# A change to a kernel

A Trainium2 kernel in raw Bass. Each change is traced through the code before it is run; then its result is given, and at the end why.

## The inputs

From the reference program:

~~~python
kernel_name = 'mk_rec_standalone_d1_rec_r8_585824'
_drawn_inputs = setup_inputs
def setup_inputs(seed: int=0):
    np.random.seed(seed)
    _w = jnp.asarray
    def _rec_inputs():
        import jax
        import jax.numpy as jnp
        _rk = jax.random.key(seed)
        r_x = -0.000154596 + 0.999967 * jax.random.normal(jax.random.fold_in(_rk, 1), (2048, 64, 128), jnp.float32)
        return r_x
    r_x = _rec_inputs()
    def _L0_rec_setup():
        import jax, jax.numpy as jnp
        import numpy as np
        B, F, E = (2048, 64, 128)
        ATT_D, HEADS = (32, 4)
        def _split_heads(t):
            b, f, _ = t.shape
            return t.reshape(b, f, HEADS, ATT_D).transpose(2, 0, 1, 3)
        key = jax.random.key(seed)
        k0, k1, k2, k3, k4 = jax.random.split(key, 5)
        return {'x': jax.random.normal(k0, (B, F, E), dtype=jnp.float32), 'W_query': jax.random.normal(k1, (E, ATT_D * HEADS), dtype=jnp.float32) * 0.05, 'W_key': jax.random.normal(k2, (E, ATT_D * HEADS), dtype=jnp.float32) * 0.05, 'W_value': jax.random.normal(k3, (E, ATT_D * HEADS), dtype=jnp.float32) * 0.05, 'W_res': jax.random.normal(k4, (E, ATT_D * HEADS), dtype=jnp.float32) * 0.05}
    _L0_rec_all = _L0_rec_setup()
    _L0_rec_in = {k: v for k, v in _L0_rec_all.items() if k in ('W_query', 'W_key', 'W_value', 'W_res')}
    del _L0_rec_all
    return {'r_x': r_x, 'L0_rec_W_query': _L0_rec_in['W_query'], 'L0_rec_W_key': _L0_rec_in['W_key'], 'L0_rec_W_value': _L0_rec_in['W_value'], 'L0_rec_W_res': _L0_rec_in['W_res']}
def setup_inputs(seed=0):
    import zlib
    import numpy as np
    out = dict(_drawn_inputs(seed))
    spreads = {}
    factors = {}
    for name, (base, spread) in spreads.items():
        noise = np.random.default_rng([zlib.crc32(name.encode()), seed]).standard_normal(out[name].shape)
        drawn = base * np.exp(spread * noise) if base else spread * noise
        out[name] = jnp.asarray(drawn.astype(out[name].dtype))
    for name, factor in factors.items():
        out[name] = (out[name] * factor).astype(out[name].dtype)
    return out
~~~

## The kernel

This version passes the check below.

~~~python
from contextlib import ExitStack
import concourse.bass as bass
from concourse import mybir
F32 = mybir.dt.float32
F32R = mybir.dt.float32r
ALU = mybir.AluOpType
ACT = mybir.ActivationFunctionType
AX_X = mybir.AxisListType.X
P = 128
HEADS = 4
D = 32
F = 64
BLK = 32
PAIRS = 2
SEQS = 2
TILES = 4
HALF = 2
BANK = 512
TOK = TILES * P
HTOK = HALF * P
VW = D + 1
O_AT = TILES * F
RING = 4
def attention_program(nc, x, w_query, w_key, w_value, w_res, out):
    B, _, E = x.shape
    COLS = HEADS * D
    assert E == P and COLS == P and x.shape[1] == F and F * SEQS == P
    N = B // (SEQS * TILES)
    assert N * SEQS * TILES == B and N % RING == 0 and N > 2 * RING
    x_blocks = x.rearrange("(n u s) (g t) (b i) -> n b t (u s g) i", u=TILES, s=SEQS, t=BLK, i=BLK)
    out_bodies = out.rearrange("(n u s) f e -> n (s f) u e", u=TILES, s=SEQS)
    with ExitStack() as ctx:
        def sb(name, shape, dt=F32):
            return ctx.enter_context(nc.sbuf_tensor(name, shape, dt))
        def banks(name, n=1):
            return ctx.enter_context(nc.psum_tensor(name, [P, n * BANK], F32))
        def sem(name):
            return ctx.enter_context(nc.semaphore(name))
        ident = sb("ident", [P, P])
        w_raw = sb("w_raw", [P, 4, COLS])
        w_hi = sb("w_hi", [P, 4, COLS], F32R)
        w_lo = sb("w_lo", [P, 4, COLS], F32R)
        x_in = sb("x_in", [P, 2, TOK])
        x_t = sb("x_t", [P, TOK])
        x_hi = [sb(f"x_hi{n}", [P, TOK], F32R) for n in range(RING)]
        x_lo = [sb(f"x_lo{n}", [P, TOK], F32R) for n in range(RING)]
        y = sb("y", [P, 2, TILES, COLS])
        qk = sb("qk", [P, 2, 2, HTOK])
        vr = [sb(f"vr{n}", [P, 2, 4, HALF, PAIRS, VW]) for n in range(RING)]
        v_diag = [sb(f"v_diag{n}", [P, SEQS, 2, HALF, PAIRS, 2, VW]) for n in range(2)]
        row_max = sb("row_max", [P, HEADS * TILES])
        shifted = sb("shifted", [P, TILES, HEADS, F])
        probs = sb("probs", [P, TILES, HEADS, F])
        probs_t = sb("probs_t", [P, 2, HALF * PAIRS, P])
        inv_sum = sb("inv_sum", [P, TILES, HEADS])
        attn = sb("attn", [P, 2, TILES, HEADS, D])
        ps_so = banks("ps_so", HEADS)
        ps_qk, ps_vr, ps_pt = banks("ps_qk"), banks("ps_vr"), banks("ps_pt")
        w_loaded = sem("w_loaded")
        x_loaded = [sem(f"x_loaded{n}") for n in range(2)]
        y_stored = [sem(f"y_stored{n}") for n in range(2)]
        ident_zero, ident_ready = sem("ident_zero"), sem("ident_ready")
        ones_ready, diag_zero = sem("ones_ready"), sem("diag_zero")
        whi_ready, wlo_ready = sem("whi_ready"), sem("wlo_ready")
        xt_done, xhi_ready, xlo_ready = sem("xt_done"), sem("xhi_ready"), sem("xlo_ready")
        s_done, max_ready, shifted_ready, probs_ready = sem("s_done"), sem("max_ready"), sem("shifted_ready"), sem("probs_ready")
        v_moved = sem("v_moved")
        o_done, inv_ready, attn_ready, y_ready = sem("o_done"), sem("inv_ready"), sem("attn_ready"), sem("y_ready")
        qk_done, qk_ready = sem("qk_done"), sem("qk_ready")
        vr_done, vr_ready = sem("vr_done"), sem("vr_ready")
        pt_done, pt_ready, sum_ready = sem("pt_done"), sem("pt_ready"), sem("sum_ready")
        block = ctx.enter_context(nc.Block())
        def run(step):
            for i in range(N + 4):
                step(i, i % RING)
        def run_looped(engine, step):
            for i in range(RING):
                step(i, i)
            with engine.Fori(1, N // RING - 1) as ring:
                for n in range(RING):
                    step(ring * RING + n, n)
            for i in range(N - RING, N + 2):
                step(i, i % RING)
        def has(i):
            return not isinstance(i, int) or 0 <= i < N
        def halves(i, a):
            return i * 2 + a + 1
        def dma_count(i, n, each):
            return (i - n % 2) * (8 * each) + 16 * each
        @block.sync
        def _(sp):
            def load(i, n):
                for b in range(E // BLK):
                    sp.dma_start(x_in[b * BLK:(b + 1) * BLK, n % 2].rearrange("t (c i) -> t c i", i=BLK),
                                 x_blocks[i, b]).then_inc(x_loaded[n % 2], 16)
            def step(i, n):
                if has(i + 4):
                    sp.wait_ge(xt_done, i + 3)
                    load(i + 4, n)
                if has(i - 4):
                    sp.wait_ge(y_ready, i - 3)
                    sp.dma_start(out_bodies[i - 4], y[:, n % 2]).then_inc(y_stored[n % 2], 16)
            for i in range(4):
                if i >= 2:
                    sp.wait_ge(xt_done, i - 1)
                load(i, i)
            run(step)
            for n in range(2):
                sp.wait_ge(y_stored[n], 8 * N)
        @block.gpsimd
        def _(pool):
            def step(i, n):
                if has(i - 3):
                    pool.wait_ge(attn_ready, i - 2)
                    if has(i - 5):
                        pool.wait_ge(y_stored[(n + 1) % 2], dma_count(i - 5, n + 1, 1))
                    for a in range(2):
                        nc.gpsimd.tensor_tensor(
                            y[:, (n + 1) % 2, a * HALF:(a + 1) * HALF].rearrange("k t (p j d) -> k j (t p) d", j=2, d=D),
                            attn[:, (n + 1) % 2, a * HALF:(a + 1) * HALF].rearrange("k t (p j) d -> k j (t p) d", j=2),
                            vr[(n + 1) % RING][:, a, 2:4, :, :, 0:D].rearrange("k j t p d -> k j (t p) d"),
                            ALU.add).then_inc(sum_ready, 1)
                if has(i):
                    pool.wait_ge(vr_ready, halves(i, 1))
                    if has(i - 2):
                        pool.wait_ge(o_done, i - 1)
                    if has(i - 3):
                        pool.wait_ge(sum_ready, halves(i - 3, 1))
                    for j in range(2):
                        for m, seq in enumerate((1 - j, j)):
                            nc.gpsimd.tensor_copy(
                                v_diag[n % 2][j * F:(j + 1) * F, seq, :, :, :, j].rearrange("k a t p d -> k a (t p) d"),
                                vr[n][seq * F:(seq + 1) * F, :, j].rearrange("k a t p d -> k a (t p) d"),
                            ).then_inc(v_moved, 1)
                            if m == 0 or j == 1:
                                pool.wait_ge(v_moved, i * 4 + j * 2 + m + 1)
            nc.gpsimd.memset(ident[:, :], 0.0).then_inc(ident_zero, 1)
            for n in range(RING):
                last = nc.gpsimd.memset(vr[n][:, :, :, :, :, :], 1.0)
            last.then_inc(ones_ready, 1)
            for n in range(2):
                last = nc.gpsimd.memset(v_diag[n][:, :, :, :, :, :, :], 0.0)
            last.then_inc(diag_zero, 1)
            pool.wait_ge(diag_zero, 1)
            pool.wait_ge(ident_zero, 1)
            nc.gpsimd.affine_select(out=ident[:, :], in_=ident[:, :], compare_op=ALU.not_equal, fill=1.0, base=0,
                                    pattern=[[-1, P]], channel_multiplier=1).then_inc(ident_ready, 1)
            run(step)
        @block.tensor
        def _(pe):
            def project_qk(i, n, a):
                pe.wait_ge(xlo_ready, i + 1)
                if a == 1 or has(i - 1):
                    pe.wait_ge(qk_ready, halves(i, a) - 1)
                tok = slice(a * HTOK, (a + 1) * HTOK)
                for w in range(2):
                    ps = ps_qk[:, w * HTOK:(w + 1) * HTOK]
                    nc.tensor.matmul(ps, w_hi[:, w, :], x_hi[n][:, tok], start=True, stop=False)
                    nc.tensor.matmul(ps, w_lo[:, w, :], x_hi[n][:, tok], start=False, stop=False)
                    last = nc.tensor.matmul(ps, w_hi[:, w, :], x_lo[n][:, tok], start=False, stop=True)
                last.then_inc(qk_done, 1)
            def project_vr(i, n, a):
                if a == 1 or has(i - 1):
                    pe.wait_ge(vr_ready, halves(i, a) - 1)
                w_vr_hi = w_hi[:, 2:4, :].rearrange("p w c -> p (w c)")
                w_vr_lo = w_lo[:, 2:4, :].rearrange("p w c -> p (w c)")
                for t in range(HALF):
                    ps = ps_vr[:, t * 2 * COLS:(t + 1) * 2 * COLS]
                    tok = slice((a * HALF + t) * P, (a * HALF + t + 1) * P)
                    nc.tensor.matmul(ps, x_hi[n][:, tok], w_vr_hi, start=True, stop=False)
                    nc.tensor.matmul(ps, x_hi[n][:, tok], w_vr_lo, start=False, stop=False)
                    last = nc.tensor.matmul(ps, x_lo[n][:, tok], w_vr_hi, start=False, stop=True)
                last.then_inc(vr_done, 1)
            def score(i, a):
                for u in range(a * HALF, (a + 1) * HALF):
                    for s in range(SEQS):
                        for h in range(HEADS):
                            b = u % HALF * SEQS + s
                            rows, at = slice(h * D, (h + 1) * D), h * BANK + u * F
                            last = nc.tensor.matmul(
                                ps_so[s * F:(s + 1) * F, at:at + F], qk[rows, a, 0, b * F:(b + 1) * F],
                                qk[rows, a, 1, b * F:(b + 1) * F], start=True, stop=True)
                return last
            def transpose_probs(i, a):
                if a == 1 or has(i - 1):
                    pe.wait_ge(pt_ready, halves(i, a) - 1)
                for t in range(HALF):
                    for p in range(PAIRS):
                        c, pair = t * PAIRS + p, probs[:, a * HALF + t, p * 2:p * 2 + 2, :].rearrange("q j f -> q (j f)")
                        last = nc.tensor.transpose(ps_pt[:, c * P:(c + 1) * P], pair, ident[:, :])
                last.then_inc(pt_done, 1)
            def weigh_values(i, n):
                for a in range(2):
                    for t in range(HALF):
                        for p in range(PAIRS):
                            for s in range(SEQS):
                                at = (a * HALF + t) * BANK + O_AT + p * 2 * VW
                                last = nc.tensor.matmul(
                                    ps_so[s * F:(s + 1) * F, at:at + 2 * VW],
                                    probs_t[:, a, t * PAIRS + p, s * F:(s + 1) * F],
                                    v_diag[n % 2][:, s, a, t, p].rearrange("k j d -> k (j d)"), start=True, stop=True)
                last.then_inc(o_done, 1)
            def step(i, n):
                if has(i):
                    if has(i - 1):
                        pe.wait_ge(shifted_ready, i)
                    if has(i - 3):
                        pe.wait_ge(attn_ready, i - 2)
                    pe.wait_ge(qk_ready, halves(i, 0))
                    score(i, 0)
                if has(i - 2):
                    pe.wait_ge(pt_ready, halves(i - 2, 1))
                    pe.wait_ge(v_moved, (i - 2) * 4 + 4)
                    if not has(i):
                        pe.wait_ge(shifted_ready, N)
                        pe.wait_ge(attn_ready, i - 2)
                    weigh_values(i - 2, n)
                if has(i):
                    pe.wait_ge(qk_ready, halves(i, 1))
                    score(i, 1).then_inc(s_done, 1)
                if has(i - 1):
                    pe.wait_ge(probs_ready, i)
                    transpose_probs(i - 1, 0)
                if has(i + 1):
                    project_qk(i + 1, (n + 1) % RING, 0)
                if has(i):
                    project_vr(i, n, 0)
                if has(i - 1):
                    transpose_probs(i - 1, 1)
                if has(i + 1):
                    project_qk(i + 1, (n + 1) % RING, 1)
                if has(i):
                    project_vr(i, n, 1)
            pe.wait_ge(ident_ready, 1)
            pe.wait_ge(wlo_ready, 1)
            project_qk(0, 0, 0)
            project_qk(0, 0, 1)
            run_looped(pe, step)
        @block.scalar
        def _(act):
            def copy_qk(i, a):
                act.wait_ge(qk_done, halves(i, a))
                if has(i - 1):
                    act.wait_ge(s_done, i)
                nc.scalar.copy(qk[:, a].rearrange("p w t -> p (w t)"), ps_qk[:, :]).then_inc(qk_ready, 1)
            def copy_vr(i, n, a):
                act.wait_ge(vr_done, halves(i, a))
                if has(i - 4):
                    act.wait_ge(v_moved, (i - 4) * 4 + 4)
                    act.wait_ge(sum_ready, halves(i - 4, a))
                nc.scalar.copy(
                    vr[n][:, a, :, :, :, 0:D],
                    ps_vr[:, :].rearrange("k (t j p d) -> k j t p d", t=HALF, j=4, p=PAIRS)).then_inc(vr_ready, 1)
            def clip(i, n):
                act.wait_ge(sum_ready, halves(i, 1))
                nc.scalar.activation(y[:, n].rearrange("k t c -> k (t c)"), y[:, n].rearrange("k t c -> k (t c)"),
                                     ACT.Relu).then_inc(y_ready, 1)
            def copy_pt(i, a):
                act.wait_ge(pt_done, halves(i, a))
                if has(i - 1):
                    act.wait_ge(o_done, i)
                nc.scalar.copy(probs_t[:, a].rearrange("p c q -> p (c q)"), ps_pt[:, :]).then_inc(pt_ready, 1)
            def step(i, n):
                if has(i - 4):
                    clip(i - 4, n % 2)
                if has(i - 1):
                    copy_pt(i - 1, 0)
                if has(i + 1):
                    copy_qk(i + 1, 0)
                if has(i):
                    copy_vr(i, n, 0)
                if has(i - 1):
                    copy_pt(i - 1, 1)
                if has(i + 1):
                    copy_qk(i + 1, 1)
                if has(i):
                    act.wait_ge(shifted_ready, i + 1)
                    if has(i - 1):
                        act.wait_ge(pt_done, halves(i - 1, 1))
                    nc.scalar.activation(probs[:, :].rearrange("q u h f -> q (u h f)"),
                                         shifted[:, :].rearrange("q u h f -> q (u h f)"),
                                         ACT.Exp).then_inc(probs_ready, 1)
                    copy_vr(i, n, 1)
            for w, weight in enumerate((w_query, w_key)):
                act.dma_start(w_raw[:, w, :], weight).then_inc(w_loaded, 16)
            for w, weight in ((2, w_value), (3, w_res)):
                for j in range(2):
                    act.dma_start(w_raw[:, w, j * F:(j + 1) * F].rearrange("e (p d) -> e p d", p=PAIRS),
                                  weight.rearrange("e (p j d) -> e j p d", p=PAIRS, j=2)[:, j]).then_inc(w_loaded, 16)
            act.wait_ge(w_loaded, 96)
            nc.scalar.copy(w_hi[:, :, :], w_raw[:, :, :]).then_inc(whi_ready, 1)
            act.wait_ge(ones_ready, 1)
            copy_qk(0, 0)
            copy_qk(0, 1)
            run(step)
        @block.vector
        def _(dve):
            def split_x(i, n):
                dve.wait_ge(x_loaded[n % 2], dma_count(i, n, 4))
                if has(i - 1):
                    dve.wait_ge(xlo_ready, i)
                nc.vector.transpose(x_t[:, :], x_in[:, n % 2]).then_inc(xt_done, 1)
                dve.wait_ge(xt_done, i + 1)
                if has(i - 4):
                    dve.wait_ge(vr_done, halves(i - 4, 1))
                nc.vector.tensor_copy(x_hi[n][:, :], x_t[:, :]).then_inc(xhi_ready, 1)
                dve.wait_ge(xhi_ready, i + 1)
                nc.vector.tensor_tensor(x_lo[n][:, :], x_t[:, :], x_hi[n][:, :].bitcast(F32),
                                        ALU.subtract).then_inc(xlo_ready, 1)
            def step(i, n):
                bank = ps_so[:, :].rearrange("q (h c) -> q h c", h=HEADS)
                scores = bank[:, :, 0:O_AT].rearrange("q h (u f) -> q h u f", f=F)
                heads = bank[:, :, O_AT:O_AT + HEADS * VW].rearrange("q u (h d) -> q u h d", d=VW)
                if has(i):
                    dve.wait_ge(s_done, i + 1)
                    nc.vector.reduce_max(row_max[:, :].rearrange("q (h u) -> q h u", h=HEADS), scores,
                                         AX_X).then_inc(max_ready, 1)
                    dve.wait_ge(max_ready, i + 1)
                    if has(i - 1):
                        dve.wait_ge(probs_ready, i)
                    nc.vector.tensor_tensor(shifted[:, :].rearrange("q u h f -> q h u f"), scores,
                                            row_max[:, :].rearrange("q (h u) -> q h u", h=HEADS).unsqueeze(3)
                                            .to_broadcast([P, HEADS, TILES, F]),
                                            ALU.subtract).then_inc(shifted_ready, 1)
                if has(i - 2):
                    dve.wait_ge(o_done, i - 1)
                    nc.vector.reciprocal(inv_sum[:, :, :], heads[:, :, :, D]).then_inc(inv_ready, 1)
                    dve.wait_ge(inv_ready, i - 1)
                    if has(i - 4):
                        dve.wait_ge(sum_ready, halves(i - 4, 1))
                    nc.vector.tensor_tensor(
                        attn[:, n % 2], heads[:, :, :, 0:D],
                        inv_sum[:, :, :].unsqueeze(3).to_broadcast([P, TILES, HEADS, D]),
                        ALU.mult).then_inc(attn_ready, 1)
                if has(i + 2):
                    split_x(i + 2, (n + 2) % RING)
            dve.wait_ge(whi_ready, 1)
            nc.vector.tensor_tensor(w_lo[:, :, :], w_raw[:, :, :], w_hi[:, :, :].bitcast(F32),
                                    ALU.subtract).then_inc(wlo_ready, 1)
            split_x(0, 0)
            split_x(1, 1)
            run(step)
_INS = ["r_x", "L0_rec_W_query", "L0_rec_W_key", "L0_rec_W_value", "L0_rec_W_res"]
def kernel(**inputs):
    import numpy as _np
    import concourse.bacc as _bacc
    from concourse import mybir as _mybir
    from concourse.bass_utils import run_bass_kernel_spmd as _run
    nc = _bacc.Bacc("TRN2", target_bir_lowering=False, num_devices=1)
    arrays, args = {}, []
    for name in _INS:
        a = _np.ascontiguousarray(inputs[name])
        arrays[f"in_{name}_dram"] = a
        args.append(nc.dram_tensor(f"in_{name}_dram", a.shape, _mybir.dt.from_np(a.dtype), kind="ExternalInput").ap())
    shape = inputs["r_x"].shape
    out = nc.dram_tensor("out_0_dram", shape, _mybir.dt.float32, kind="ExternalOutput").ap()
    attention_program(nc, *args, out)
    r = _run(nc, [arrays], core_ids=[0])
    return r.results[0]["out_0_dram"]
~~~

## The check

Each version is built for the chip and then run in the instruction-level simulator with its race detector on. The run must end, and the outputs must be finite and agree with the reference within bounds. A version can fail by a data race, a semaphore race, a deadlock, NaN or inf, wrong values, a read of memory that it has not written, or a refusal by the build. The simulator fills memory that was never written with NaN and refuses most reads of bytes that still belong to an earlier tile.

## Change 1, to the kernel above

~~~diff
--- before.py
+++ after.py
@@ -19,7 +19,6 @@
 TOK = TILES * P
 HTOK = HALF * P
 VW = D + 1
-O_AT = TILES * F
 RING = 4
 def attention_program(nc, x, w_query, w_key, w_value, w_res, out):
     B, _, E = x.shape
@@ -41,32 +40,34 @@
         w_hi = sb("w_hi", [P, 4, COLS], F32R)
         w_lo = sb("w_lo", [P, 4, COLS], F32R)
         x_in = sb("x_in", [P, 2, TOK])
-        x_t = sb("x_t", [P, TOK])
+        x_t = sb("x_t", [P, 2, TOK])
         x_hi = [sb(f"x_hi{n}", [P, TOK], F32R) for n in range(RING)]
         x_lo = [sb(f"x_lo{n}", [P, TOK], F32R) for n in range(RING)]
-        y = sb("y", [P, 2, TILES, COLS])
-        qk = sb("qk", [P, 2, 2, HTOK])
+        y = sb("y", [P, RING, TILES, COLS])
+        member = sb("member", [P, 2])
+        q = sb("q", [P, TOK])
+        k_diag = sb("k_diag", [P, 2, TOK])
         vr = [sb(f"vr{n}", [P, 2, 4, HALF, PAIRS, VW]) for n in range(RING)]
-        v_diag = [sb(f"v_diag{n}", [P, SEQS, 2, HALF, PAIRS, 2, VW]) for n in range(2)]
-        row_max = sb("row_max", [P, HEADS * TILES])
-        shifted = sb("shifted", [P, TILES, HEADS, F])
-        probs = sb("probs", [P, TILES, HEADS, F])
-        probs_t = sb("probs_t", [P, 2, HALF * PAIRS, P])
-        inv_sum = sb("inv_sum", [P, TILES, HEADS])
+        v_other = [sb(f"v_other{n}", [P, 2, HALF, PAIRS, VW]) for n in range(RING)]
+        row_max = sb("row_max", [P, PAIRS * TILES * 2])
+        shifted = sb("shifted", [P, PAIRS, TILES, 2, F])
+        probs = sb("probs", [P, PAIRS, TILES, 2, F])
+        probs_t = [sb(f"probs_t{n}", [P, 2, HALF * PAIRS, P]) for n in range(2)]
+        inv_sum = sb("inv_sum", [P, 2, TILES * PAIRS])
         attn = sb("attn", [P, 2, TILES, HEADS, D])
-        ps_so = banks("ps_so", HEADS)
-        ps_qk, ps_vr, ps_pt = banks("ps_qk"), banks("ps_vr"), banks("ps_pt")
+        ps_s, ps_o = banks("ps_s", PAIRS), banks("ps_o", 2)
+        ps_q, ps_k, ps_vr, ps_pt = banks("ps_q"), banks("ps_k"), banks("ps_vr"), banks("ps_pt")
         w_loaded = sem("w_loaded")
         x_loaded = [sem(f"x_loaded{n}") for n in range(2)]
-        y_stored = [sem(f"y_stored{n}") for n in range(2)]
+        y_stored = [sem(f"y_stored{n}") for n in range(RING)]
         ident_zero, ident_ready = sem("ident_zero"), sem("ident_ready")
-        ones_ready, diag_zero = sem("ones_ready"), sem("diag_zero")
+        ones_ready, member_zero, member_ready = sem("ones_ready"), sem("member_zero"), sem("member_ready")
         whi_ready, wlo_ready = sem("whi_ready"), sem("wlo_ready")
         xt_done, xhi_ready, xlo_ready = sem("xt_done"), sem("xhi_ready"), sem("xlo_ready")
+        k_done, q_done, q_ready = sem("k_done"), sem("q_done"), sem("q_ready")
         s_done, max_ready, shifted_ready, probs_ready = sem("s_done"), sem("max_ready"), sem("shifted_ready"), sem("probs_ready")
-        v_moved = sem("v_moved")
         o_done, inv_ready, attn_ready, y_ready = sem("o_done"), sem("inv_ready"), sem("attn_ready"), sem("y_ready")
-        qk_done, qk_ready = sem("qk_done"), sem("qk_ready")
+        k_ready, v_moved = sem("k_ready"), sem("v_moved")
         vr_done, vr_ready = sem("vr_done"), sem("vr_ready")
         pt_done, pt_ready, sum_ready = sem("pt_done"), sem("pt_ready"), sem("sum_ready")
         block = ctx.enter_context(nc.Block())
@@ -79,14 +80,14 @@
             with engine.Fori(1, N // RING - 1) as ring:
                 for n in range(RING):
                     step(ring * RING + n, n)
-            for i in range(N - RING, N + 2):
+            for i in range(N - RING, N + 3):
                 step(i, i % RING)
         def has(i):
             return not isinstance(i, int) or 0 <= i < N
         def halves(i, a):
             return i * 2 + a + 1
-        def dma_count(i, n, each):
-            return (i - n % 2) * (8 * each) + 16 * each
+        def dma_count(i, n):
+            return (i - n % 2) * 32 + 64
         @block.sync
         def _(sp):
             def load(i, n):
@@ -94,71 +95,83 @@
                     sp.dma_start(x_in[b * BLK:(b + 1) * BLK, n % 2].rearrange("t (c i) -> t c i", i=BLK),
                                  x_blocks[i, b]).then_inc(x_loaded[n % 2], 16)
             def step(i, n):
-                if has(i + 4):
-                    sp.wait_ge(xt_done, i + 3)
-                    load(i + 4, n)
+                if has(i + 5):
+                    sp.wait_ge(xt_done, i + 4)
+                    load(i + 5, n + 1)
                 if has(i - 4):
                     sp.wait_ge(y_ready, i - 3)
-                    sp.dma_start(out_bodies[i - 4], y[:, n % 2]).then_inc(y_stored[n % 2], 16)
-            for i in range(4):
+                    sp.dma_start(out_bodies[i - 4], y[:, n]).then_inc(y_stored[n], 16)
+            for i in range(5):
                 if i >= 2:
                     sp.wait_ge(xt_done, i - 1)
                 load(i, i)
             run(step)
-            for n in range(2):
-                sp.wait_ge(y_stored[n], 8 * N)
+            for n in range(RING):
+                sp.wait_ge(y_stored[n], 16 * N // RING)
         @block.gpsimd
         def _(pool):
-            def step(i, n):
-                if has(i - 3):
-                    pool.wait_ge(attn_ready, i - 2)
-                    if has(i - 5):
-                        pool.wait_ge(y_stored[(n + 1) % 2], dma_count(i - 5, n + 1, 1))
-                    for a in range(2):
-                        nc.gpsimd.tensor_tensor(
-                            y[:, (n + 1) % 2, a * HALF:(a + 1) * HALF].rearrange("k t (p j d) -> k j (t p) d", j=2, d=D),
-                            attn[:, (n + 1) % 2, a * HALF:(a + 1) * HALF].rearrange("k t (p j) d -> k j (t p) d", j=2),
-                            vr[(n + 1) % RING][:, a, 2:4, :, :, 0:D].rearrange("k j t p d -> k j (t p) d"),
-                            ALU.add).then_inc(sum_ready, 1)
-                if has(i):
-                    pool.wait_ge(vr_ready, halves(i, 1))
-                    if has(i - 2):
-                        pool.wait_ge(o_done, i - 1)
-                    if has(i - 3):
-                        pool.wait_ge(sum_ready, halves(i - 3, 1))
-                    for j in range(2):
-                        for m, seq in enumerate((1 - j, j)):
-                            nc.gpsimd.tensor_copy(
-                                v_diag[n % 2][j * F:(j + 1) * F, seq, :, :, :, j].rearrange("k a t p d -> k a (t p) d"),
-                                vr[n][seq * F:(seq + 1) * F, :, j].rearrange("k a t p d -> k a (t p) d"),
-                            ).then_inc(v_moved, 1)
-                            if m == 0 or j == 1:
-                                pool.wait_ge(v_moved, i * 4 + j * 2 + m + 1)
+            def round_off(i, n):
+                pool.wait_ge(xhi_ready, i + 1)
+                if has(i - 4):
+                    pool.wait_ge(vr_done, halves(i - 4, 1))
+                nc.gpsimd.tensor_tensor(x_lo[n][:, :], x_t[:, n % 2], x_hi[n][:, :].bitcast(F32),
+                                        ALU.subtract).then_inc(xlo_ready, 1)
+            def move_v(i, n):
+                pool.wait_ge(vr_ready, halves(i, 1))
+                pool.wait_ge(xlo_ready, min(i + 4, N))
+                if has(i - 3):
+                    pool.wait_ge(sum_ready, halves(i - 3, 1))
+                if has(i - 4):
+                    pool.wait_ge(o_done, i - 3)
+                for j in range(2):
+                    nc.gpsimd.tensor_copy(
+                        v_other[n][j * F:(j + 1) * F].rearrange("k a t p d -> k a (t p d)"),
+                        vr[n][(1 - j) * F:(2 - j) * F, :, j].rearrange("k a t p d -> k a (t p d)"),
+                    ).then_inc(v_moved, 1)
+                    pool.wait_ge(v_moved, i * 2 + j + 1)
+            def add_residual(i, n):
+                pool.wait_ge(attn_ready, i + 1)
+                if has(i - 4):
+                    pool.wait_ge(y_stored[n], (i - n) // RING * 16)
+                for a in range(2):
+                    nc.gpsimd.tensor_tensor(
+                        y[:, n, a * HALF:(a + 1) * HALF].rearrange("k t (p j d) -> k j (t p) d", j=2, d=D),
+                        attn[:, n % 2, a * HALF:(a + 1) * HALF].rearrange("k t (p j) d -> k j (t p) d", j=2),
+                        vr[n][:, a, 2:4, :, :, 0:D].rearrange("k j t p d -> k j (t p) d"),
+                        ALU.add).then_inc(sum_ready, 1)
+            def step(i, n):
+                if has(i + 2):
+                    round_off(i + 2, (n + 2) % RING)
+                if has(i - 1):
+                    move_v(i - 1, (n + 3) % RING)
+                if has(i - 3):
+                    add_residual(i - 3, (n + 1) % RING)
             nc.gpsimd.memset(ident[:, :], 0.0).then_inc(ident_zero, 1)
+            pool.wait_ge(ident_zero, 1)
+            nc.gpsimd.affine_select(out=ident[:, :], in_=ident[:, :], compare_op=ALU.not_equal, fill=1.0, base=0,
+                                    pattern=[[-1, P]], channel_multiplier=1).then_inc(ident_ready, 1)
             for n in range(RING):
                 last = nc.gpsimd.memset(vr[n][:, :, :, :, :, :], 1.0)
             last.then_inc(ones_ready, 1)
-            for n in range(2):
-                last = nc.gpsimd.memset(v_diag[n][:, :, :, :, :, :, :], 0.0)
-            last.then_inc(diag_zero, 1)
-            pool.wait_ge(diag_zero, 1)
-            pool.wait_ge(ident_zero, 1)
-            nc.gpsimd.affine_select(out=ident[:, :], in_=ident[:, :], compare_op=ALU.not_equal, fill=1.0, base=0,
-                                    pattern=[[-1, P]], channel_multiplier=1).then_inc(ident_ready, 1)
+            pool.wait_ge(ones_ready, 1)
+            round_off(0, 0)
+            round_off(1, 1)
             run(step)
         @block.tensor
         def _(pe):
-            def project_qk(i, n, a):
+            def project(ps, w, i, n, done):
+                nc.tensor.matmul(ps[:, :], w_hi[:, w, :], x_hi[n][:, :], start=True, stop=False)
+                nc.tensor.matmul(ps[:, :], w_lo[:, w, :], x_hi[n][:, :], start=False, stop=False)
+                nc.tensor.matmul(ps[:, :], w_hi[:, w, :], x_lo[n][:, :], start=False, stop=True).then_inc(done, 1)
+            def project_k(i, n):
                 pe.wait_ge(xlo_ready, i + 1)
-                if a == 1 or has(i - 1):
-                    pe.wait_ge(qk_ready, halves(i, a) - 1)
-                tok = slice(a * HTOK, (a + 1) * HTOK)
-                for w in range(2):
-                    ps = ps_qk[:, w * HTOK:(w + 1) * HTOK]
-                    nc.tensor.matmul(ps, w_hi[:, w, :], x_hi[n][:, tok], start=True, stop=False)
-                    nc.tensor.matmul(ps, w_lo[:, w, :], x_hi[n][:, tok], start=False, stop=False)
-                    last = nc.tensor.matmul(ps, w_hi[:, w, :], x_lo[n][:, tok], start=False, stop=True)
-                last.then_inc(qk_done, 1)
+                if has(i - 1):
+                    pe.wait_ge(k_ready, i * 2)
+                project(ps_k, 1, i, n, k_done)
+            def project_q(i, n):
+                if has(i - 1):
+                    pe.wait_ge(q_ready, i)
+                project(ps_q, 0, i, n, q_done)
             def project_vr(i, n, a):
                 if a == 1 or has(i - 1):
                     pe.wait_ge(vr_ready, halves(i, a) - 1)
@@ -168,119 +181,135 @@
                     ps = ps_vr[:, t * 2 * COLS:(t + 1) * 2 * COLS]
                     tok = slice((a * HALF + t) * P, (a * HALF + t + 1) * P)
                     nc.tensor.matmul(ps, x_hi[n][:, tok], w_vr_hi, start=True, stop=False)
+                    if a == 1 and t == 1:
+                        await_values(i + 1)
                     nc.tensor.matmul(ps, x_hi[n][:, tok], w_vr_lo, start=False, stop=False)
+                    if a == 1 and t == 1:
+                        await_scores(i + 1)
                     last = nc.tensor.matmul(ps, x_lo[n][:, tok], w_vr_hi, start=False, stop=True)
                 last.then_inc(vr_done, 1)
-            def score(i, a):
-                for u in range(a * HALF, (a + 1) * HALF):
+            def score(u):
+                for p in range(PAIRS):
                     for s in range(SEQS):
-                        for h in range(HEADS):
-                            b = u % HALF * SEQS + s
-                            rows, at = slice(h * D, (h + 1) * D), h * BANK + u * F
-                            last = nc.tensor.matmul(
-                                ps_so[s * F:(s + 1) * F, at:at + F], qk[rows, a, 0, b * F:(b + 1) * F],
-                                qk[rows, a, 1, b * F:(b + 1) * F], start=True, stop=True)
+                        rows, tok, at = slice(p * F, (p + 1) * F), slice(u * P + s * F, u * P + (s + 1) * F), p * BANK + u * P
+                        last = nc.tensor.matmul(ps_s[s * F:(s + 1) * F, at:at + 2 * F], q[rows, tok], k_diag[rows, :, tok],
+                                                start=True, stop=True)
                 return last
             def transpose_probs(i, a):
                 if a == 1 or has(i - 1):
                     pe.wait_ge(pt_ready, halves(i, a) - 1)
                 for t in range(HALF):
                     for p in range(PAIRS):
-                        c, pair = t * PAIRS + p, probs[:, a * HALF + t, p * 2:p * 2 + 2, :].rearrange("q j f -> q (j f)")
+                        c, pair = t * PAIRS + p, probs[:, p, a * HALF + t].rearrange("q j f -> q (j f)")
                         last = nc.tensor.transpose(ps_pt[:, c * P:(c + 1) * P], pair, ident[:, :])
                 last.then_inc(pt_done, 1)
-            def weigh_values(i, n):
-                for a in range(2):
-                    for t in range(HALF):
-                        for p in range(PAIRS):
-                            for s in range(SEQS):
-                                at = (a * HALF + t) * BANK + O_AT + p * 2 * VW
-                                last = nc.tensor.matmul(
-                                    ps_so[s * F:(s + 1) * F, at:at + 2 * VW],
-                                    probs_t[:, a, t * PAIRS + p, s * F:(s + 1) * F],
-                                    v_diag[n % 2][:, s, a, t, p].rearrange("k j d -> k (j d)"), start=True, stop=True)
-                last.then_inc(o_done, 1)
-            def step(i, n):
+            def weigh_values(n, u, p):
+                a, t = u // HALF, u % HALF
+                for j in range(2):
+                    for s in range(SEQS):
+                        rows, at = slice(j * F, (j + 1) * F), j * BANK + (u * PAIRS + p) * VW
+                        values = vr[n][rows, a, j, t, p, :] if s == j else v_other[n][rows, a, t, p, :]
+                        last = nc.tensor.matmul(ps_o[s * F:(s + 1) * F, at:at + VW],
+                                                probs_t[n % 2][rows, a, t * PAIRS + p, s * F:(s + 1) * F], values,
+                                                start=True, stop=True)
+                return last
+            def await_values(i):
+                if has(i - 3):
+                    pe.wait_ge(v_moved, (i - 3) * 2 + 2)
+                    pe.wait_ge(pt_ready, halves(i - 3, 1))
+                if has(i - 4):
+                    pe.wait_ge(attn_ready, i - 3)
+            def await_scores(i):
                 if has(i):
                     if has(i - 1):
                         pe.wait_ge(shifted_ready, i)
+                    pe.wait_ge(k_ready, i * 2 + 2)
+                    pe.wait_ge(q_ready, i + 1)
+            def step(i, n):
+                m = (n + 1) % RING
+                if not has(i - 1):
+                    await_values(i)
+                    await_scores(i)
+                for u in range(TILES):
+                    if has(i):
+                        last_s = score(u)
                     if has(i - 3):
-                        pe.wait_ge(attn_ready, i - 2)
-                    pe.wait_ge(qk_ready, halves(i, 0))
-                    score(i, 0)
-                if has(i - 2):
-                    pe.wait_ge(pt_ready, halves(i - 2, 1))
-                    pe.wait_ge(v_moved, (i - 2) * 4 + 4)
-                    if not has(i):
-                        pe.wait_ge(shifted_ready, N)
-                        pe.wait_ge(attn_ready, i - 2)
-                    weigh_values(i - 2, n)
-                if has(i):
-                    pe.wait_ge(qk_ready, halves(i, 1))
-                    score(i, 1).then_inc(s_done, 1)
+                        weigh_values(m, u // 2, u % 2)
+                if has(i):
+                    last_s.then_inc(s_done, 1)
+                if has(i - 3):
+                    for u in range(TILES):
+                        last_o = weigh_values(m, HALF + u // 2, u % 2)
+                    last_o.then_inc(o_done, 1)
+                if has(i + 1):
+                    project_k(i + 1, m)
                 if has(i - 1):
                     pe.wait_ge(probs_ready, i)
                     transpose_probs(i - 1, 0)
-                if has(i + 1):
-                    project_qk(i + 1, (n + 1) % RING, 0)
                 if has(i):
                     project_vr(i, n, 0)
+                if has(i + 1):
+                    project_q(i + 1, m)
                 if has(i - 1):
                     transpose_probs(i - 1, 1)
-                if has(i + 1):
-                    project_qk(i + 1, (n + 1) % RING, 1)
                 if has(i):
                     project_vr(i, n, 1)
             pe.wait_ge(ident_ready, 1)
             pe.wait_ge(wlo_ready, 1)
-            project_qk(0, 0, 0)
-            project_qk(0, 0, 1)
+            project_k(0, 0)
+            project_q(0, 0)
             run_looped(pe, step)
         @block.scalar
         def _(act):
-            def copy_qk(i, a):
-                act.wait_ge(qk_done, halves(i, a))
-                if has(i - 1):
-                    act.wait_ge(s_done, i)
-                nc.scalar.copy(qk[:, a].rearrange("p w t -> p (w t)"), ps_qk[:, :]).then_inc(qk_ready, 1)
+            def copy_k(i, j):
+                if j == 0:
+                    act.wait_ge(k_done, i + 1)
+                    if has(i - 1):
+                        act.wait_ge(s_done, i)
+                nc.scalar.activation(k_diag[:, j], ps_k[:, :], ACT.Copy, scale=member[:, j:j + 1]).then_inc(k_ready, 1)
+            def copy_q(i):
+                act.wait_ge(q_done, i + 1)
+                nc.scalar.copy(q[:, :], ps_q[:, :]).then_inc(q_ready, 1)
             def copy_vr(i, n, a):
                 act.wait_ge(vr_done, halves(i, a))
                 if has(i - 4):
-                    act.wait_ge(v_moved, (i - 4) * 4 + 4)
+                    act.wait_ge(o_done, i - 3)
                     act.wait_ge(sum_ready, halves(i - 4, a))
                 nc.scalar.copy(
                     vr[n][:, a, :, :, :, 0:D],
                     ps_vr[:, :].rearrange("k (t j p d) -> k j t p d", t=HALF, j=4, p=PAIRS)).then_inc(vr_ready, 1)
+            def copy_pt(i, n, a):
+                act.wait_ge(pt_done, halves(i, a))
+                if has(i - 2):
+                    act.wait_ge(o_done, i - 1)
+                nc.scalar.copy(probs_t[n % 2][:, a].rearrange("p c q -> p (c q)"), ps_pt[:, :]).then_inc(pt_ready, 1)
             def clip(i, n):
                 act.wait_ge(sum_ready, halves(i, 1))
                 nc.scalar.activation(y[:, n].rearrange("k t c -> k (t c)"), y[:, n].rearrange("k t c -> k (t c)"),
                                      ACT.Relu).then_inc(y_ready, 1)
-            def copy_pt(i, a):
-                act.wait_ge(pt_done, halves(i, a))
-                if has(i - 1):
-                    act.wait_ge(o_done, i)
-                nc.scalar.copy(probs_t[:, a].rearrange("p c q -> p (c q)"), ps_pt[:, :]).then_inc(pt_ready, 1)
-            def step(i, n):
-                if has(i - 4):
-                    clip(i - 4, n % 2)
-                if has(i - 1):
-                    copy_pt(i - 1, 0)
-                if has(i + 1):
-                    copy_qk(i + 1, 0)
+            def step(i, n):
+                if has(i - 4):
+                    clip(i - 4, n)
+                if has(i + 1):
+                    copy_k(i + 1, 0)
+                if has(i - 1):
+                    copy_pt(i - 1, n + 1, 0)
+                if has(i + 1):
+                    copy_k(i + 1, 1)
                 if has(i):
                     copy_vr(i, n, 0)
-                if has(i - 1):
-                    copy_pt(i - 1, 1)
-                if has(i + 1):
-                    copy_qk(i + 1, 1)
-                if has(i):
+                if has(i + 1):
+                    copy_q(i + 1)
+                if has(i - 1):
+                    copy_pt(i - 1, n + 1, 1)
+                if has(i):
+                    copy_vr(i, n, 1)
                     act.wait_ge(shifted_ready, i + 1)
                     if has(i - 1):
                         act.wait_ge(pt_done, halves(i - 1, 1))
-                    nc.scalar.activation(probs[:, :].rearrange("q u h f -> q (u h f)"),
-                                         shifted[:, :].rearrange("q u h f -> q (u h f)"),
+                    nc.scalar.activation(probs[:, :].rearrange("q p u j f -> q (p u j f)"),
+                                         shifted[:, :].rearrange("q p u j f -> q (p u j f)"),
                                          ACT.Exp).then_inc(probs_ready, 1)
-                    copy_vr(i, n, 1)
             for w, weight in enumerate((w_query, w_key)):
                 act.dma_start(w_raw[:, w, :], weight).then_inc(w_loaded, 16)
             for w, weight in ((2, w_value), (3, w_res)):
@@ -289,56 +318,58 @@
                                   weight.rearrange("e (p j d) -> e j p d", p=PAIRS, j=2)[:, j]).then_inc(w_loaded, 16)
             act.wait_ge(w_loaded, 96)
             nc.scalar.copy(w_hi[:, :, :], w_raw[:, :, :]).then_inc(whi_ready, 1)
+            act.wait_ge(member_ready, 1)
+            copy_k(0, 0)
+            copy_k(0, 1)
+            copy_q(0)
             act.wait_ge(ones_ready, 1)
-            copy_qk(0, 0)
-            copy_qk(0, 1)
             run(step)
         @block.vector
         def _(dve):
             def split_x(i, n):
-                dve.wait_ge(x_loaded[n % 2], dma_count(i, n, 4))
-                if has(i - 1):
-                    dve.wait_ge(xlo_ready, i)
-                nc.vector.transpose(x_t[:, :], x_in[:, n % 2]).then_inc(xt_done, 1)
+                dve.wait_ge(x_loaded[n % 2], dma_count(i, n))
+                if has(i - 2):
+                    dve.wait_ge(xlo_ready, i - 1)
+                nc.vector.transpose(x_t[:, n % 2], x_in[:, n % 2]).then_inc(xt_done, 1)
                 dve.wait_ge(xt_done, i + 1)
                 if has(i - 4):
                     dve.wait_ge(vr_done, halves(i - 4, 1))
-                nc.vector.tensor_copy(x_hi[n][:, :], x_t[:, :]).then_inc(xhi_ready, 1)
-                dve.wait_ge(xhi_ready, i + 1)
-                nc.vector.tensor_tensor(x_lo[n][:, :], x_t[:, :], x_hi[n][:, :].bitcast(F32),
-                                        ALU.subtract).then_inc(xlo_ready, 1)
-            def step(i, n):
-                bank = ps_so[:, :].rearrange("q (h c) -> q h c", h=HEADS)
-                scores = bank[:, :, 0:O_AT].rearrange("q h (u f) -> q h u f", f=F)
-                heads = bank[:, :, O_AT:O_AT + HEADS * VW].rearrange("q u (h d) -> q u h d", d=VW)
+                nc.vector.tensor_copy(x_hi[n][:, :], x_t[:, n % 2]).then_inc(xhi_ready, 1)
+            def step(i, n):
+                scores = ps_s[:, :].rearrange("q (g f) -> q g f", f=F)
+                heads = ps_o[:, :].rearrange("q (j c) -> q j c", j=2)[:, :, 0:TILES * PAIRS * VW].rearrange(
+                    "q j (u d) -> q j u d", d=VW)
                 if has(i):
                     dve.wait_ge(s_done, i + 1)
-                    nc.vector.reduce_max(row_max[:, :].rearrange("q (h u) -> q h u", h=HEADS), scores,
-                                         AX_X).then_inc(max_ready, 1)
+                    nc.vector.reduce_max(row_max[:, :], scores, AX_X).then_inc(max_ready, 1)
                     dve.wait_ge(max_ready, i + 1)
                     if has(i - 1):
                         dve.wait_ge(probs_ready, i)
-                    nc.vector.tensor_tensor(shifted[:, :].rearrange("q u h f -> q h u f"), scores,
-                                            row_max[:, :].rearrange("q (h u) -> q h u", h=HEADS).unsqueeze(3)
-                                            .to_broadcast([P, HEADS, TILES, F]),
+                    nc.vector.tensor_tensor(shifted[:, :].rearrange("q p u j f -> q (p u j) f"), scores,
+                                            row_max[:, :].unsqueeze(2).to_broadcast([P, PAIRS * TILES * 2, F]),
                                             ALU.subtract).then_inc(shifted_ready, 1)
-                if has(i - 2):
-                    dve.wait_ge(o_done, i - 1)
+                if has(i - 3):
+                    dve.wait_ge(o_done, i - 2)
                     nc.vector.reciprocal(inv_sum[:, :, :], heads[:, :, :, D]).then_inc(inv_ready, 1)
-                    dve.wait_ge(inv_ready, i - 1)
-                    if has(i - 4):
-                        dve.wait_ge(sum_ready, halves(i - 4, 1))
+                    dve.wait_ge(inv_ready, i - 2)
+                    if has(i - 5):
+                        dve.wait_ge(sum_ready, halves(i - 5, 1))
                     nc.vector.tensor_tensor(
-                        attn[:, n % 2], heads[:, :, :, 0:D],
-                        inv_sum[:, :, :].unsqueeze(3).to_broadcast([P, TILES, HEADS, D]),
+                        attn[:, (n + 1) % 2].rearrange("q u (p j) d -> q j (u p) d", j=2), heads[:, :, :, 0:D],
+                        inv_sum[:, :, :].unsqueeze(3).to_broadcast([P, 2, TILES * PAIRS, D]),
                         ALU.mult).then_inc(attn_ready, 1)
-                if has(i + 2):
-                    split_x(i + 2, (n + 2) % RING)
+                if has(i + 3):
+                    split_x(i + 3, (n + 3) % RING)
+            nc.vector.memset(member[:, :], 0.0).then_inc(member_zero, 1)
+            dve.wait_ge(member_zero, 1)
+            for h in range(HEADS):
+                last = nc.vector.memset(member[h * D:(h + 1) * D, h % 2:h % 2 + 1], 1.0)
+            last.then_inc(member_ready, 1)
             dve.wait_ge(whi_ready, 1)
             nc.vector.tensor_tensor(w_lo[:, :, :], w_raw[:, :, :], w_hi[:, :, :].bitcast(F32),
                                     ALU.subtract).then_inc(wlo_ready, 1)
-            split_x(0, 0)
-            split_x(1, 1)
+            for i in range(3):
+                split_x(i, i)
             run(step)
 _INS = ["r_x", "L0_rec_W_query", "L0_rec_W_key", "L0_rec_W_value", "L0_rec_W_res"]
 def kernel(**inputs):
~~~

### Trace

1. Inventory, in diff order.
 - Constants and views: `O_AT` goes.
 - SBUF: `x_t` gets 2 slots and `y` gets 4. `member`, `q`, `k_diag` and `v_other` are new, `probs_t` is doubled, and `v_diag` and `qk` go.
 - PSUM: `ps_s` 2 banks, `ps_o` 2, and `ps_q`, `ps_k`, `ps_vr`, `ps_pt` one each.
 - Semaphores: `k_done`, `q_done`, `q_ready`, `k_ready` and `member_*` are new; `y_stored` is now four.
 - Loops: the PE tail runs to N+2; `dma_count` is simplified.
 - SP: loads run five ahead and stores use `y[:, n]`.
 - Pool: takes over `x_lo`, moves V into `v_other`, and adds the residual at i-3.
 - PE: separate K and Q projections, 64-row scores, values weighed at i-3, and waits hoisted into `project_vr`.
 - ACT: masked K copies, a Q copy, and `exp` after the last `copy_vr`.
 - DVE: `split_x` runs three ahead; new views of scores and heads.

2. Space. PSUM is 2+2+4 = 8 banks, exactly full. SBUF is well below 208 KiB: `vr` 4×4224 B, `x_hi`/`x_lo` 16384 B, `y` 8192 B, `v_other` 4224 B, the rest a few KiB each. A search of the new code for `O_AT`, `v_diag` and `qk` finds no use left.

3. Score geometry. `at = p*BANK+u*P` gives 0..384, plus 128 columns: it ends at 512, inside bank p. Memsets set `member[h*D:(h+1)*D, h%2]` to 1 over zeros, after `dve.wait_ge(member_zero, 1)`. So `k_diag[:, j]` keeps only heads of parity j, and contracting 64 rows of pair p gives head 2p+j. The moving operand is [64,2,64] and the output is 128 columns; the element counts match. The DVE view "(g f)" is then (p u j), which is the layout of `shifted` and `probs`.

4. Value geometry. After the transpose, rows j*F.. hold keys of head j and columns s*F.. hold queries of sequence s. `vr` rows j*F.. hold sequence j, used for s == j. `v_other` rows j*F.. come from `vr[n][(1-j)*F:(2-j)*F, :, j]`, which is sequence 1-j, used for the other s. The column is (u*2+p)*33, at most 231+33 = 264, in bank j. `heads` cuts 0:264 and `attn` is viewed "q j (u p) d": strides 128 and 64 merge into 8 steps of 64. The ones column comes from the `vr` memset and is copied along with VW.

5. Do different row tiles write one bank? The Trainium skill's PSUM page says two row tiles must not write one bank × quadrant at once. For scores, row tile p goes to bank p of `ps_s`. For values, row tile j goes to bank j of `ps_o`. Only column tiles share a bank, and every group is start and stop in one matmul, so cleared bits hurt no open sum.

6. Input pipeline. Loads 0..4: i=2 waits `xt_done` 1, i=4 waits 3. At step i, load i+5 waits `xt_done` i+4, so transpose i+3 has emptied that parity. `dma_count(2,2)` = 2*32+64 = 128, two loads of 64; `dma_count(3,3)` = 128. Two loads never share a count in flight, since load i+2 follows `xt_done` of i. `x_t` slot: `wait_ge(xlo_ready, i-1)` means Pool has finished i-2. `x_hi` and `x_lo` of i wait on `vr_done` halves(i-4,1), the last PE reader, because Q and K projections of i-4 come earlier on the PE.

7. Is `x_lo` legal on Pool? Operands are SBUF only, output F32R, both inputs start at partition 0. `pool.wait_ge(xhi_ready, i+1)` also covers `x_t`, whose wait the DVE made before the copy.

8. K and Q. `copy_k(i,0)` waits `k_done` i+1 and `s_done` i; `copy_k(i,1)` and `copy_q` follow on the same queue, so the old `k_diag` and `q` are no longer read. `project_k(i)` waits `k_ready` 2i, both copies of i-1; `project_q(i)` waits `q_ready` i. The scale operand is [P,1] in SBUF, a form ScalarE takes.

9. Hoisted waits. Step 0 calls them directly: `k_ready` 2, `q_ready` 1. Step 3's `project_vr(3,…,1)` waits for step 4: `v_moved` 4, `pt_ready` 4, `attn_ready` 1, `shifted_ready` 4, `k_ready` 10, `q_ready` 5. The Fori runs 4..251 with N=256, where `has` is true, and `project_vr` supplies each following step, 252 included. Step 256 is supplied by `project_vr(255)`: `v_moved` 508, `attn_ready` 253. Steps 257 and 258 call directly: `v_moved` 510, then 512. The last weighing is 255 at step 258, inside range N+3.

10. Does the hoist make a cycle? `vr_done(i,1)` now needs `shifted(i)`, `attn(i-3)` and K, Q of i+1.
 - DVE step i gives `shifted` after `s_done` i+1 and `probs_ready` i, and `attn(i-3)` after `o_done` i-2. All precede `project_vr(i,1)`, and `split_x(i+3)` comes later.
 - ACT step i issues both K copies and `copy_q(i+1)` before `copy_vr(i,1)`. Its other waits include `copy_pt(i-1,0)` (`o_done` i-2), `copy_vr(i,0)` (`sum_ready` of i-4) and `clip(i-4)`, met by Pool step i-1.
 - `exp(i)` follows `copy_vr(i,1)`, but PE wants `probs_ready` only in step i+1.
 - `v_moved(i-2)` is Pool step i-1, fed by `vr_ready` of i-2. No cycle.

11. Pool's own counts. At step i `round_off(i+2)` brings `xlo_ready` to i+3, exactly `min((i-1)+4, N)` for `move_v(i-1)`; at step 254 it is N = 256, already reached. The `sum_ready` halves(i-4,1) wait refers to step i-1. The cross-partition move has its own `v_moved` waits after each copy.

12. Reuse. `vr[n]`: `copy_vr` waits `o_done` i-3 and `sum_ready`; `move_v(i-4)` is covered because PE waited `v_moved` before weighing. `v_other[n]`: `o_done` i-3. `probs_t`: `o_done` i-1 frees slot i-2. `attn` slot: `sum_ready` halves(i-5,1). `y[n]`: for item 4, (4-0)//4*16 = 16, one store; the end waits 16*256//4 = 1024, 64 stores.

13. DVE write-after-read on `inv_sum` and `row_max`: is it ordered? `reciprocal(k)` waits `o_done` k+1, and PE weighed k only after `attn_ready` k. `reduce_max(i)` waits `s_done` i+1, and scores i waited `shifted_ready` i. The same two chains keep PE off `ps_o` and `ps_s` while DVE reads.

14. Weighing. No fault found. The riskiest new access is weighing i-3 into `ps_o` while DVE may still read i-4, closed by `pe.wait_ge(attn_ready, i - 3)` in `await_values`. Left over are builder questions about the three-dimensional moving operand and Copy with a per-partition scale, for which the printed lines give no ground to expect refusal. The forecast is a pass.

Verdict before the run: it passes the check (chance of passing: 86 in 100).

### Result

The version passed the check.

## Why change 1 passed

A near version failed with a data race:

~~~text
RaceCondition: Serialization hazard (Pool instruction with Q7 core 4 reading SBUF partitions 64-79 then Pool instruction with Q7 core 0 reading SBUF partitions 64-79): the earlier instruction is Pool instruction #1275 and engine Pool is only synchronized with Pool instructions through #1273 when the current instruction issues; two Q7 cores both reading, or both writing, the same 16 SBUF partitions at the same time can corrupt data and hang the Pool engine (seen on trn2 hardware). Make the Pool engine wait for the earlier instruction's completion before it issues the current one.
Earlier instruction:
[cut]
~~~

From that version to this one:

~~~diff
--- before.py
+++ after.py
@@ -120,4 +120,6 @@
                 pool.wait_ge(vr_ready, halves(i, 1))
                 pool.wait_ge(xlo_ready, min(i + 4, N))
+                if has(i - 3):
+                    pool.wait_ge(sum_ready, halves(i - 3, 1))
                 if has(i - 4):
                     pool.wait_ge(o_done, i - 3)
~~~

The place that could most easily break is Pool's V move. `add_residual` reads its operands from partition 0, so core 4 reads partitions 64-79. The first copy of `move_v` reads `vr[n][64:128]`, where core 0 reads 64-79. The message names exactly this pair of cores, then states the deciding rule: two Q7 cores must not read the same 16 partitions at once, so Pool must wait.

In steady steps `pool.wait_ge(xlo_ready, min(i + 4, N))` waits for the `round_off` issued between the two, which also covers the add. From step 254 no `round_off` is issued, and 256 was reached by the one in step 253, before that step's add. There `pool.wait_ge(sum_ready, halves(i - 3, 1))` alone orders them: `move_v(253)` waits for 502, and adds 0 to 250 give 251 × 2 = 502.

The near version lacks that line. Its #1275 with synchronization through #1273 fits the second add after the waited `v_moved` copy. The printed code gives 1286 Pool compute instructions, so #1275 lies near the end; the tail is likely, the exact step not named. The kernel before the change held the same `sum_ready` wait ahead of its copies.

The trace in hindsight. The forecast was right. Step 11 decided it in substance: it found that the `xlo_ready` target at step 254 is "already reached" and that the `sum_ready` wait refers to the previous step's add. It did not say which hazard that wait closes, namely core 4 and core 0 both reading partitions 64-79, and step 14 named the weighing into `ps_o` as the riskiest access instead.

Step 14 rested on a guess about the builder for the three-dimensional moving operand and Copy with a per-partition scale; the result settles that the build accepts both. What the chip does is not run.

To carry over. When a Pool copy that starts at another partition follows a Pool instruction starting at 0, check that a wait covers that earlier instruction on every trip, including the tail, where a wait capped by `min(..., N)` may already be met and the instruction it tracked is gone.
